# A change to a kernel

A Trainium2 kernel in raw Bass. Each change is traced through the code before it is run; then its result is given, and at the end why.

## The inputs

From the reference program:

~~~python
kernel_name = 'mk_cond_resid_d1_seqx_r2_6301cc'
_drawn_inputs = setup_inputs
def setup_inputs(seed: int=0):
    np.random.seed(seed)
    _w = jnp.asarray
    def _rec_inputs():
        import jax
        import jax.numpy as jnp
        _rk = jax.random.key(seed)
        x = -0.0002928 + 1 * jax.random.normal(jax.random.fold_in(_rk, 1), (8, 512, 512), jnp.float32)
        _lenS = 512 - jax.random.randint(jax.random.fold_in(_rk, 7), (8,), 0, max(1, 512 // 4) + 1, jnp.int32)
        _lenS2 = 512 - jax.random.randint(jax.random.fold_in(_rk, 8), (8,), 0, max(1, 512 // 4) + 1, jnp.int32)
        cond_1024 = 0.0061147 + 1.02565 * jax.random.normal(jax.random.fold_in(_rk, 11), (8, 512), jnp.float32)
        return (x, cond_1024)
    x, cond_1024 = _rec_inputs()
    def _L0_cond_setup():
        import jax, jax.numpy as jnp
        import numpy as np
        D_MODEL = 512
        NUM_HEADS = 16
        HEAD_DIM = D_MODEL // NUM_HEADS
        def _split_heads(t):
            B, S, _ = t.shape
            return t.reshape(B, S, NUM_HEADS, HEAD_DIM).transpose(0, 2, 1, 3)
        key = jax.random.key(seed)
        ks = jax.random.split(key, 8)
        B, S = (4, 512)
        scale = 1.0 / np.sqrt(D_MODEL)
        return {'x': jax.random.normal(ks[0], (B, S, D_MODEL), jnp.float32), 'tokens': jax.random.normal(ks[1], (B, 1, D_MODEL), jnp.float32), 'Wq': jax.random.normal(ks[2], (D_MODEL, D_MODEL), jnp.float32) * scale, 'bq': jnp.zeros((D_MODEL,), jnp.float32), 'Wk': jax.random.normal(ks[3], (D_MODEL, D_MODEL), jnp.float32) * scale, 'bk': jnp.zeros((D_MODEL,), jnp.float32), 'Wv': jax.random.normal(ks[4], (D_MODEL, D_MODEL), jnp.float32) * scale, 'bv': jnp.zeros((D_MODEL,), jnp.float32)}
    _L0_cond_all = _L0_cond_setup()
    _L0_cond_in = {k: v for k, v in _L0_cond_all.items() if k in ('Wq', 'bq', 'Wk', 'bk', 'Wv', 'bv')}
    del _L0_cond_all
    return {'x': x, 'cond_1024': cond_1024, 'L0_cond_Wq': _L0_cond_in['Wq'], 'L0_cond_bq': _L0_cond_in['bq'], 'L0_cond_Wk': _L0_cond_in['Wk'], 'L0_cond_bk': _L0_cond_in['bk'], 'L0_cond_Wv': _L0_cond_in['Wv'], 'L0_cond_bv': _L0_cond_in['bv']}
def setup_inputs(seed=0):
    import zlib
    import numpy as np
    out = dict(_drawn_inputs(seed))
    spreads = {'L0_cond_bq': (0.0, 0.38), 'L0_cond_bk': (0.0, 0.8), 'L0_cond_bv': (0.0, 0.1)}
    factors = {}
    for name, (base, spread) in spreads.items():
        noise = np.random.default_rng([zlib.crc32(name.encode()), seed]).standard_normal(out[name].shape)
        drawn = base * np.exp(spread * noise) if base else spread * noise
        out[name] = jnp.asarray(drawn.astype(out[name].dtype))
    for name, factor in factors.items():
        out[name] = (out[name] * factor).astype(out[name].dtype)
    return out
~~~

## The kernel

This version passes the check below. Parts that the changes do not touch are left out, as marked.

~~~python
from contextlib import ExitStack
import concourse.bass as bass
from concourse import mybir
F32 = mybir.dt.float32
F32R = mybir.dt.float32r
ALU = mybir.AluOpType
ACT = mybir.ActivationFunctionType
AXX = mybir.AxisListType.X
P = 128
B, S, D = 8, 512, 512
H, HD = 16, 32
KC = D // P
G = B * KC
NSLOT = 3
NB = 2
SLOTS = 16
SCALE = float(HD) ** -0.5
FIN = 4
WARM, WARM_MORE, V_AHEAD, MORE_AT = 4, 2, 7, 22
MAX_LEAD = 9
FIRST_PROJ = (1, 2, 3, 3, 3, 3, 3, 2, 2, 2, 2, 2, 2, 2, 2, 2)
PROJ = (1, 1, 3, 3, 3, 3, 3, 3, 3, 3, 3, 2, 2, 1, 1, 1)
VALUES_AT, TOTALS_BEHIND = 1, 1
TURN_AT = 9
V_AT, X_AT, Q_HI_AT, K_HI_AT = 4, 5, 10, 16
Q_LO_AT, K_LO_AT = 11, 17
FINISH_AT = (1, 1, 1, 1)
SUMS_AT = (4, 6)
EARLY = 7
MAXIMA = ((1, 1, 2, 1, 1, 1, 1, 1, 1, 0, 1, 1, 1, 1, 1, 1),
          (2, 0, 2, 2, 2, 1, 0, 0, 1, 0, 2, 1, 2, 0, 1, 2),
          (0, 2, 2, 2, 2, 1, 1, 0, 1, 1, 1, 0, 2, 0, 1, 2),
          (0, 2, 2, 2, 2, 0, 0, 1, 1, 1, 2, 0, 1, 2, 0, 1),
          (1, 1, 0, 0, 1, 1, 1, 0, 1, 1, 1, 0, 0, 2, 0, 1),
          (1, 1, 1, 1, 0, 1, 0, 1, 1, 0, 0, 0, 0, 0, 0, 0))
EARLY_V_AT, EARLY_Q_HI_AT, EARLY_Q_LO_AT, EARLY_K_HI_AT, EARLY_K_LO_AT = 17, 6, 7, 10, 11
EARLY_PROJ = ((1, 1, 3, 3, 3, 3, 2, 2, 4, 2, 4, 2, 3, 0, 1, 2),
# ... lines 38 to 41 left out
LAST_V_AT = 18
END_VALUES_AT = ((2, 12), (13,), (1, 8))
END_TURN_AT = 2
END_KEY_SUMS_AT = (10, 12)
END_SUMS_AT = 12
POOL_ADDS = 2
END_BANKS = ((1, 4, 3), (2, 12, 4))
LAST_EARLY = (0, 1)
LAST_ORDER = (0, 2, 3)
def cond_attention(nc, xT, condT, wqT, wkT, wvT, biasT, outT):
    with ExitStack() as ctx:
        def sb(name, shape, dt=F32):
            return ctx.enter_context(nc.sbuf_tensor(name, shape, dt))
        def sem(name):
            return ctx.enter_context(nc.semaphore(name))
        Qs = sb("Qs", [P, NSLOT, 4, S], F32R)
        Ks = sb("Ks", [P, NSLOT, 4, S], F32R)
        Pt = sb("Pt", [P, KC, 4, S])
        A = sb("A", [P, 4, S])
        room = nc.sbuf_base
        sb("weights", [P, 6, KC, D])
        after = room + 4 * 4 * KC * D
        Wh = nc.alloc_sbuf_tensor_at("Wh", [P, 2, KC, D], F32R, offset=room)
        Wl = nc.alloc_sbuf_tensor_at("Wl", [P, 2, KC, D], F32R, offset=room + 4 * 2 * KC * D)
        Wvh = nc.alloc_sbuf_tensor_at("Wvh", [P, KC, D], F32R, offset=after)
        Wvl = nc.alloc_sbuf_tensor_at("Wvl", [P, KC, D], F32R, offset=after + 4 * KC * D)
        Pt2 = nc.alloc_sbuf_tensor_at("Pt2", [P, KC, 4, S], F32, offset=room)
        A2 = nc.alloc_sbuf_tensor_at("A2", [P, 4, S], F32, offset=after)
        ends = nc.alloc_sbuf_tensor_at("ends", [P, 4, S], F32, offset=after + 4 * KC * D)
        Xh = sb("Xh", [P, 2, KC, S], F32R)
        Xl = sb("Xl", [P, 2, KC, S], F32R)
        V = sb("V", [P, 2, KC, D])
        xr = sb("xr", [P, 2, S])
        hi = sb("hi", [P, 2, S], F32R)
        lo = sb("lo", [P, 2, S], F32R)
        res = sb("res", [P, S])
        rr = sb("rr", [P, S])
        ot = sb("ot", [P, S])
        rc = sb("rc", [P, 16])
        mf = sb("mf", [P, 2, 16])
        mx = sb("mx", [P, 2, 32], F32R)
        mt = sb("mt", [P, 2, 32])
        ones = sb("ones", [P, HD])
        cT = sb("cT", [P, KC, 32])
        sel = sb("sel", [P, 32])
        part_sums = sb("part_sums", [P, 2, 4, 16])
# ... lines 88 to 90 left out
        bank = [ctx.enter_context(nc.psum_tensor(f"bank{i}", [P, 512], F32)) for i in range(8)]
        MXB = bank[0:2]
        STB = bank[2:4]
        OB = bank[4:6]
        RB = bank[6:8]
# ... lines 96 to 99 left out
        d_x = [sem(f"d_x{i}") for i in range(2)]
# ... lines 101 to 103 left out
        d_res = sem("d_res")
        d_res_last = sem("d_res_last")
        d_out = sem("d_out")
# ... lines 107 to 112 left out
        p_a = sem("p_a")
# ... lines 114 to 116 left out
        a_x = sem("a_x")
        a_hi = sem("a_hi")
        a_v = sem("a_v")
        a_e = sem("a_e")
# ... lines 121 to 126 left out
        v_mx = sem("v_mx")
        v_mt = sem("v_mt")
        v_s = sem("v_s")
        v_f = sem("v_f")
# ... lines 131 to 135 left out
        t_pj = sem("t_pj")
        t_vj = sem("t_vj")
        t_mx = sem("t_mx")
        t_st = sem("t_st")
        t_pv = sem("t_pv")
        t_l = sem("t_l")
        wdram = [wqT, wkT, wvT]
        wraw = [Pt[:, i, :, :] for i in range(3)]
        xraw = Pt[:, 3, :, :]
        part = [rr, ot]
        RANGES = ((0, 1), (1, 2), (2, 4))
        turns = {}
        def ring_bank(use):
            return RB[turns[use] % NB]
        def freed(use):
            kind, g = use
            return {"q": (v_lo, 2 * g + 1), "k": (v_lo, 2 * g + 2), "v": (a_v, g + 1)}[kind]
        def v_bank():
            return ring_bank(("v", G - 1))
        def k_bank():
            return ring_bank(("k", G - 1))
        st_bank_of, st_bank_before, last_use = [], [], [-4, -3, -2, -1]
        for u in range(SLOTS * G):
# ... lines 159 to 165 left out
            last_use[i] = u
        def st_bank(u):
            return (STB + [v_bank(), MXB[1]])[st_bank_of[u]] if u >= SLOTS * (G - 3) else STB[st_bank_of[u]]
        def o_bank(g):
            return {G - 3: k_bank(), G - 2: OB[1], G - 1: OB[0]}[g] if g >= G - 3 else OB[g % 2]
        def sums_bank(g):
            return MXB[0] if g == G - 2 else o_bank(G - 3)
        def hi_part(qk, g):
            return A[:, qk, :].bitcast(F32R) if g == 1 else hi[:, qk, :]
        def lo_part(qk, g):
            return A[:, 2 + qk, :].bitcast(F32R) if g == 1 else lo[:, qk, :]
        def parts_before(g):
            return {0: None, 1: None, 2: 0}.get(g, g - 1)
        def stack_home(g):
            if g < G - 4:
                return g % NSLOT, g // NSLOT + 1
            return (NSLOT, 1) if g == G - 4 else ((g - 4) % NSLOT, (g - 4) // NSLOT + 2)
        def stack_before(g):
            return g - NSLOT if g < G - 4 else g - 4
        def stack_landed(e, qk, g):
            home, n = stack_home(g)
            e.wait_ge(d_st[home][qk], 16 * 3 * n)
        def stacked(qk, g):
            home, _ = stack_home(g)
            return (Xh, Xl)[qk][:, 0, :, :] if home == NSLOT else (Qs, Ks)[qk][:, home, :, :]
        def maxima_at(t, n):
            return 1 if t < G - EARLY else MAXIMA[t - (G - EARLY)][n] if t < G - 1 else 0
        def exponentials(g):
            return Pt2 if g in (G - 3, G - 1) else Pt
        def added_up(g):
            return {G - 4: V[:, 0, :, :], G - 3: A2[:, :, :], G - 1: V[:, 0, :, :]}.get(g, A[:, :, :])
        def res_rows(g):
            i = g - (G - 4)
            return (hi, lo)[i // 2][:, i % 2, :].bitcast(F32) if i >= 0 else res[:, :]
        def out_rows(g):
            return ends[:, g - (G - 4), :] if g >= G - 4 else ot[:, :]
        def st_unit(g, kc, j):
            return SLOTS * g + 4 * kc + j + 1
        def finished(g, i):
            return FIN * g + i
        def due(t, n, at, ahead, first=0):
            g = t - at // SLOTS + ahead
            return g if n == at % SLOTS and first <= g < G else None
        def projected(t, n, at, early_at):
            for g in (t + 3, t + 2):
                slot = at if g < G - EARLY + 3 else early_at
                if 3 <= g < G and SLOTS * (g - 3) + slot == SLOTS * t + n:
                    return g
            return None
        def tensor_program(e):
            order = []
            def take(use):
                turns[use] = len(order)
                order.append(use)
                if len(order) > NB:
                    e.wait_ge(*freed(order[-1 - NB]))
                return ring_bank(use)
            def x_wait(b, kc):
                if b == 0:
                    e.wait_ge(v_x, kc + 1)
                else:
                    e.wait_ge(p_x, KC * (b - 1) + kc + 1)
            def project_qk(qk, g, n):
# ... lines 229 to 235 left out
                if b == 0 and c == 0 and qk == 0 and i < 2:
                    e.wait_ge((a_x, v_x)[i], kc + 1)
                if b >= 1 and c == 0 and qk == 0 and i == 0:
                    x_wait(b, kc)
# ... lines 240 to 244 left out
            def weights_wait(qk, c, i):
                if i == 0:
                    e.wait_ge(a_w, 2 * c + qk + 1)
                elif i == 2 and c < 2:
                    e.wait_ge(v_w, 2 * c + qk + 1)
                elif i == 2:
                    e.wait_ge(p_w, KC + 2 * (c - 2) + qk + 1)
            def warm_up():
                e.wait_ge(v_c, 2)
                for i in range(WARM):
                    e.matmul(MXB[0][:, 0:256], res[:, 0:P], res[:, 0:256], start=True, stop=True)
            def warm_up_more():
                for i in range(WARM_MORE):
                    e.matmul(MXB[0][:, 0:64], res[:, 0:P], res[:, 0:64], start=True, stop=True)
            def condition(qk, i):
                c0, c1 = RANGES[i]
                if qk == 0 and i == 0:
                    e.wait_ge(d_c, 16)
                if i >= 1:
                    e.wait_ge(a_tc, 2 * (i - 1) + qk + 1)
                for c in range(c0, c1):
                    e.wait_ge(d_w[qk][c], 16)
                for kc in range(KC):
                    m = e.matmul(STB[qk][32 * kc:32 * kc + 32, c0 * P:c1 * P], cT[:, kc, :],
                                 wraw[qk][:, c0:c1, kc * P:(kc + 1) * P], start=True, stop=True)
                m.then_inc(t_tc, 1)
            def condition_sum(qk, i):
                c0, c1 = RANGES[i]
                if qk == 0 and i == 0:
                    e.wait_ge(p_sel, 5)
                else:
                    e.wait_ge(v_tb, 2 * i + qk)
                e.wait_ge(a_tc, 2 * i + qk + 1)
                for c in range(c0, c1):
                    m = e.matmul(OB[0][:, (qk * KC + c) * B:(qk * KC + c + 1) * B], part[qk][:, c * P:(c + 1) * P],
                                 sel[:, 0:B], start=True, stop=True)
                m.then_inc(t_tb, 1)
# ... lines 282 to 296 left out
            def project(kind, g, n):
                if kind == "v":
                    project_v(g, n)
                else:
                    project_qk("qk".index(kind), g, n)
# ... lines 302 to 314 left out
            def scores(g, n):
                kc, j = divmod(n, 4)
                q, k = stacked(0, g), stacked(1, g)
                if n == 0:
                    e.wait_ge(d_mr[g % 2], 64 * (g // 2 + 1))
                    if g < NSLOT:
                        e.wait_ge(p_ks, g + 1)
                    if g == G - 4:
                        e.wait_ge(d_ks, 16)
                u = SLOTS * g + n
                if st_bank_before[u] >= 0:
                    e.wait_ge(a_e, st_bank_before[u] + 1)
                elif u < 2:
                    e.wait_ge(a_tc, 5 + u)
                elif st_bank_of[u] == 2:
                    e.wait_ge(a_v, G)
                else:
                    e.wait_ge(v_mx, SLOTS * G)
                e.matmul(st_bank(u)[:, :], k[0:98, j, kc * P:(kc + 1) * P], q[0:98, j, :],
                         start=True, stop=True).then_inc(t_st, 1)
            def values(g, chunks):
                b, c = divmod(g, KC)
                if 0 in chunks:
                    if g == G - 3:
                        e.wait_ge(v_ml, 1)
                    elif g >= G - 2:
                        e.wait_ge(v_f, finished(g - 3, FIN))
                    elif g >= 2:
                        e.wait_ge(v_f, finished(g - 2, FIN))
                if g == 0:
                    e.wait_ge(v_tb, 6)
                for kc in chunks:
                    if c == 0:
                        e.wait_ge(a_v, KC * b + kc + 1)
                    e.wait_ge(a_e, st_unit(g, kc, 3))
                    for j in range(4):
                        h = 4 * c + j
                        m = e.matmul(o_bank(g)[32 * j:32 * j + 32, :], V[:, b % 2, kc, h * HD:(h + 1) * HD],
                                     exponentials(g)[:, kc, j, :], start=(kc == 0), stop=(kc == KC - 1))
                    m.then_inc(t_pv, 1)
            def totals(g, bk):
                e.wait_ge(v_s, 2 * (g + 1))
                for j in range(4):
                    m = e.matmul(bk[32 * j:32 * j + 32, 0:16], sel[:, :], part_sums[:, g % 2, j, :],
                                 start=True, stop=True)
                m.then_inc(t_l, 1)
            def end_totals(g):
                e.wait_ge(v_mx, SLOTS * G)
                e.wait_ge(v_f, finished(g - 1, 1))
                totals(g, MXB[0])
            def last_sums(g, parts):
                for kc in parts:
                    if kc == 0:
                        if g == G - 1:
                            e.wait_ge(v_f, finished(G - 3, FIN))
                            e.wait_ge(v_a, 1)
                        else:
                            e.wait_ge(v_f, finished(G - 3, 1))
                            e.wait_ge(p_a, 3 * g + POOL_ADDS)
                    else:
                        e.wait_ge(a_e, st_unit(g, kc, 3))
                    for j in range(4):
                        m = e.matmul(sums_bank(g)[32 * j:32 * j + 32, :], ones[:, :],
                                     added_up(g)[:, j, :] if kc == 0 else exponentials(g)[:, kc, j, :],
                                     start=(kc == 0), stop=(kc == KC - 1))
                if KC - 1 in parts:
                    m.then_inc(t_l, 1)
            warm_up()
            condition(0, 0)
            warm_up_more()
# ... lines 385 to 420 left out
            for t in range(G):
# ... lines 422 to 424 left out
                    work = [(k, t + 3, n) for k in kinds for n in range(12)]
                    done = 0
                for n in range(SLOTS):
                    scores(t, n)
                    count = 0
                    if t < G - EARLY:
                        count = (PROJ if t else FIRST_PROJ)[n]
                    elif t < G - 2:
                        count = EARLY_PROJ[t - (G - EARLY)][n]
                    todo = work[done:done + count]
                    done += len(todo)
                    for m in range(maxima_at(t, n)):
                        if m > 0:
                            for k, g, p in todo[:1]:
                                project(k, g, p)
                            todo = todo[1:]
                        maxima(u, held)
                        u, held = u + 1, None
                    for k, g, p in todo:
                        project(k, g, p)
                    if i < 0 and n == VALUES_AT and t >= 1:
                        values(t - 1, range(TOTALS_BEHIND))
                        if t >= 2:
                            e.wait_ge(v_mx, u - 1)
                            totals(t - 2, MXB[u % 2])
                            held = t - 2
                        values(t - 1, range(TOTALS_BEHIND, KC))
                    elif i < 0:
                        pass
                    elif i == 0 and n == END_VALUES_AT[i][0]:
                        values(t - 1, (0, 1, 2, 3) if len(END_VALUES_AT[i]) == 1 else (0, 1))
                    elif n == END_VALUES_AT[i][0]:
# ... lines 457 to 467 left out
        def scalar_program(e):
            def w_hi(qk, c):
                e.wait_ge(d_w[qk][c], 16)
                e.activation(Wh[:, qk, c, :], wraw[qk][:, c, :], ACT.Copy).then_inc(a_w, 1)
            def wv_hi(kc):
                e.wait_ge(d_w[2][kc], 16)
                e.activation(Wvh[:, kc, :], wraw[2][:, kc, :], ACT.Copy).then_inc(a_wv, 1)
            def x0_hi(kc):
                e.wait_ge(d_x0[kc], 16)
                e.activation(Xh[:, 0, kc, :], xraw[:, kc, :], ACT.Copy).then_inc(a_x, 1)
            def x_hi(b, kc):
                n = KC * (b - 1) + kc
                e.wait_ge(d_x[n % 2], 16 * (n // 2 + 1))
                if b >= 2 and kc == 0:
                    e.wait_ge(t_pj, 2 * KC * (b - 1))
                    e.wait_ge(t_vj, KC * (b - 1))
                e.activation(Xh[:, b % 2, kc, :], xr[:, n % 2, :], ACT.Copy).then_inc(a_x, 1)
            def copy_part(qk, i):
                c0, c1 = RANGES[i]
                e.wait_ge(t_tc, 2 * i + qk + 1)
                e.activation(part[qk][:, c0 * P:c1 * P], STB[qk][:, c0 * P:c1 * P], ACT.Copy).then_inc(a_tc, 1)
            def qk_hi(qk, g):
                b, c = divmod(g, KC)
                e.wait_ge(t_pj, 2 * g + qk + 1)
                if b == 0:
                    e.wait_ge(v_tb, 2 * min(c, 2) + qk + 1)
                if (before := parts_before(g)) is not None:
                    stack_landed(e, qk, before)
                e.activation(hi_part(qk, g), ring_bank(("qk"[qk], g))[:, :], ACT.Identity,
                             bias=tb[:, qk, c, b:b + 1]).then_inc(a_hi, 1)
            def v_copy(g):
                b, c = divmod(g, KC)
                e.wait_ge(t_vj, g + 1)
                if b >= 2 and c == 0:
                    e.wait_ge(t_pv, KC * KC * (b - 1))
                e.activation(V[:, b % 2, c, :], ring_bank(("v", g))[:, :], ACT.Copy).then_inc(a_v, 1)
            def exps(g, n):
                kc, j = divmod(n, 4)
                u = SLOTS * g + n
                if n == 0 and g == G - 3:
                    e.wait_ge(t_pj, 2 * G)
                elif j == 0 and g >= 1 and g != G - 3:
                    before = g - 1 if g < G - 3 else g - 2
                    e.wait_ge(t_pv, KC * before + kc + 1)
                    e.wait_ge(p_a, 3 * before + max(kc, 1))
                e.wait_ge(t_st, u + 1)
                e.activation(exponentials(g)[:, kc, j, :], st_bank(u)[:, :], ACT.Exp, scale=SCALE).then_inc(a_e, 1)
            e.wait_ge(v_c, 1)
            e.dma_start(cT[:, :, 0:B], condT).then_inc(d_c, 16)
            x0_hi(0)
            w_hi(0, 0)
            x0_hi(1)
            copy_part(0, 0)
# ... lines 521 to 549 left out
            for t in range(G):
                for n in range(SLOTS):
                    exps(t, n)
                    if (g := projected(t, n, V_AT, EARLY_V_AT)) is not None and g < G - 1:
                        v_copy(g)
                    if SLOTS * t + n == SLOTS * (G - 4) + LAST_V_AT:
                        v_copy(G - 1)
                    if (g := due(t, n, X_AT, 3, 3)) is not None and g + KC < G:
                        x_hi(g // KC + 1, g % KC)
                    if (g := projected(t, n, Q_HI_AT, EARLY_Q_HI_AT)) is not None:
                        qk_hi(0, g)
                    if (g := projected(t, n, K_HI_AT, EARLY_K_HI_AT)) is not None:
                        qk_hi(1, g)
        def vector_program(e):
            def w_lo(qk, c):
                e.wait_ge(a_w, 2 * c + qk + 1)
                e.tensor_tensor(Wl[:, qk, c, :], wraw[qk][:, c, :], Wh[:, qk, c, :].bitcast(F32),
                                ALU.subtract).then_inc(v_w, 1)
            def x0_lo(kc):
                e.wait_ge(a_x, kc + 1)
                e.tensor_tensor(Xl[:, 0, kc, :], xraw[:, kc, :], Xh[:, 0, kc, :].bitcast(F32),
                                ALU.subtract).then_inc(v_x, 1)
            def bias(qk, i):
                c0, c1 = RANGES[i]
                e.wait_ge(t_tb, 2 * i + qk + 1)
                if i == 0 and qk == 0:
                    e.wait_ge(v_b2, 1)
                e.tensor_tensor(tb[:, qk, c0:c1, :],
                                OB[0][:, (qk * KC + c0) * B:(qk * KC + c1) * B].rearrange("p (c b) -> p c b", b=B),
                                b2[:, qk, c0:c1].unsqueeze(2).to_broadcast([P, c1 - c0, B]), ALU.add).then_inc(v_tb, 1)
            def qk_lo(qk, g):
                b, c = divmod(g, KC)
                e.wait_ge(a_hi, 2 * g + qk + 1)
                if (before := parts_before(g)) is not None:
                    stack_landed(e, qk, before)
                e.scalar_tensor_tensor(lo_part(qk, g), ring_bank(("qk"[qk], g))[:, :], tb[:, qk, c, b:b + 1],
                                       hi_part(qk, g).bitcast(F32), ALU.add, ALU.subtract).then_inc(v_lo, 1)
            def row_maxima(u):
                g, m = divmod(u, SLOTS)
                qc, j = divmod(m, 4)
                if m == 0 and g >= 2:
                    e.wait_ge(p_ml, g - 1)
                to = k_bank() if g == G - 1 else mf[:, g % 2, :]
                e.wait_ge(t_mx, u + 1)
                e.reduce_max(to[:, 4 * j + qc:4 * j + qc + 1], MXB[u % 2][:, :], AXX).then_inc(v_mx, 1)
            def last_parts():
                e.wait_ge(v_mx, SLOTS * G)
                e.wait_ge(v_mt, G - 2)
                m, g = k_bank()[:, 0:16], G - 1
                e.tensor_copy(mx[:, g % 2, 0:16], m).then_inc(v_mh, 1)
                e.wait_ge(v_mh, 1)
                e.tensor_tensor(mx[:, g % 2, 16:32], m, mx[:, g % 2, 0:16].bitcast(F32),
                                ALU.subtract).then_inc(v_ml, 1)
            def maxima_turned(g):
                if g < G - 1:
                    e.wait_ge(p_ml, g + 1)
                else:
                    e.wait_ge(v_ml, 1)
                if g >= 2:
                    e.wait_ge(d_mr[g % 2], 64 * (g // 2))
                e.transpose(mt[:, g % 2, :], mx[:, g % 2, :].bitcast(F32)).then_inc(v_mt, 1)
            def key_sums(g, i):
                if i == 0:
                    e.wait_ge(p_a, 3 * (g + 1))
                    if g >= 2:
                        e.wait_ge(t_l, g - 1)
                e.tensor_reduce(part_sums[:, g % 2, 2 * i:2 * i + 2, :].rearrange("p j n -> p (j n)"),
                                added_up(g)[:, 2 * i:2 * i + 2, :].rearrange("p j (n i) -> p (j n) i", i=32), AXX, ALU.add,
                                apply_transpose=True).then_inc(v_s, 1)
            def sums_inverted(g, bk):
                e.wait_ge(t_l, g + 1)
                if g >= 1:
                    e.wait_ge(v_f, finished(g - 1, FIN))
                e.reciprocal(rc[:, :], bk[:, 0:16]).then_inc(v_f, 1)
            def last_sums_inverted(g):
                e.wait_ge(t_l, g + 1)
                e.wait_ge(v_f, finished(g - 1, FIN))
                e.transpose(rr[:, :], sums_bank(g)[:, :]).then_inc(v_s, 1)
                e.wait_ge(v_s, g + G - 1)
                e.reciprocal(rc[:, :], rr[:, :].rearrange("p (n i) -> p n i", i=32)[:, :, 0]).then_inc(v_f, 1)
            def add_first():
                e.wait_ge(v_s, 2 * (G - 3))
                e.wait_ge(a_e, st_unit(G - 1, 1, 3))
                e.tensor_tensor(added_up(G - 1), Pt2[:, 0, :, :], Pt2[:, 1, :, :], ALU.add).then_inc(v_a, 1)
            def inverse_turned(g):
                e.wait_ge(v_f, finished(g, 1))
                e.transpose(rr[:, :].rearrange("p (n i) -> p n i", i=32),
                            rc[:, :].unsqueeze(2).to_broadcast([P, 16, 32])).then_inc(v_f, 1)
            def normalised(g):
                O = o_bank(g)
                e.wait_ge(v_f, finished(g, 2))
                e.wait_ge(t_pv, KC * (g + 1))
                e.tensor_tensor(O[:, :], O[:, :], rr[:, :], ALU.mult).then_inc(v_f, 1)
            def added(g):
                O = o_bank(g)
                c = g % KC
                e.wait_ge(v_f, finished(g, 3))
                if g < G - 4:
                    e.wait_ge(d_res, 16 * (g + 1))
                else:
                    e.wait_ge(d_res_last, 64)
                if 1 <= g < G - 4:
                    e.wait_ge(d_out, 16 * g)
                e.scalar_tensor_tensor(out_rows(g), O[:, :], bqk[:, 2, c:c + 1], res_rows(g),
                                       ALU.add, ALU.add).then_inc(v_f, 1)
            e.memset(cT[:, :, :], 0.0).then_inc(v_c, 1)
            e.memset(res[:, 0:256], 0.0).then_inc(v_c, 1)
            e.memset(ones[:, :], 1.0).then_inc(v_c, 1)
            x0_lo(0)
# ... lines 659 to 664 left out
            e.wait_ge(d_b, 16)
            e.tensor_tensor(b2[:, :, :], bqk[:, 0:2, :], bqk[:, 0:2, :], ALU.add).then_inc(v_b2, 1)
            for g in (0, 1):
                for qk in (0, 1):
# ... lines 669 to 679 left out
            for t in range(G - 1):
# ... lines 681 to 683 left out
                for n in range(SLOTS):
                    for _ in range(maxima_at(t, n)):
                        row_maxima(u)
                        u += 1
                    if t < G - 2 and (g := due(t, n, TURN_AT if t < G - 3 else END_TURN_AT, 1, 1)) is not None:
                        maxima_turned(g)
                    if (g := projected(t, n, Q_LO_AT, EARLY_Q_LO_AT)) is not None:
                        qk_lo(0, g)
                    if t < G - 3 and (g := due(t, n, FINISH_AT[0], -2)) is not None:
                        sums_inverted(g, MXB[u % 2])
                    if t < G - 3 and (g := due(t, n, FINISH_AT[1], -2)) is not None:
                        inverse_turned(g)
                    if t < G - 3 and (g := due(t, n, FINISH_AT[2], -2)) is not None:
                        normalised(g)
                    if t < G - 3 and (g := due(t, n, FINISH_AT[3], -2)) is not None:
                        added(g)
                    if (g := projected(t, n, K_LO_AT, EARLY_K_LO_AT)) is not None:
                        qk_lo(1, g)
                    if t < G - 2 and (g := due(t, n, sums_at[0], -1)) is not None:
                        key_sums(g, 0)
                    if t < G - 2 and (g := due(t, n, sums_at[1], -1)) is not None:
                        key_sums(g, 1)
            def finish(g):
                sums_inverted(g, MXB[0])
                inverse_turned(g)
                normalised(g)
                added(g)
# ... lines 711 to 721 left out
                normalised(g)
                added(g)
        def pool_program(e):
            def x_lo(b, kc):
                n = KC * (b - 1) + kc
                e.wait_ge(a_x, KC + n + 1)
                e.tensor_tensor(Xl[:, b % 2, kc, :], xr[:, n % 2, :], Xh[:, b % 2, kc, :].bitcast(F32),
                                ALU.subtract).then_inc(p_x, 1)
            def parts(g):
                e.wait_ge(v_mx, SLOTS * (g + 1))
                if g >= 2:
                    e.wait_ge(v_mt, g - 1)
                e.tensor_copy(mx[:, g % 2, 0:16], mf[:, g % 2, :]).then_inc(p_mh, 1)
                e.wait_ge(p_mh, g + 1)
                e.tensor_tensor(mx[:, g % 2, 16:32], mf[:, g % 2, :], mx[:, g % 2, 0:16].bitcast(F32),
                                ALU.subtract).then_inc(p_ml, 1)
            def add(g, kc):
# ... lines 739 to 741 left out
                if kc == 1 and g == G - 4:
                    e.wait_ge(t_pv, KC * (G - KC))
                elif kc == 1 and g == G - 3:
                    e.wait_ge(t_vj, G)
                elif kc == 1 and g == G - 2:
                    e.wait_ge(v_s, 2 * (G - 4))
                elif kc == 1 and g >= 1:
                    e.wait_ge(v_s, 2 * g)
                if kc > 1:
                    e.wait_ge(p_a, 3 * g + kc - 1)
                e.wait_ge(a_e, st_unit(g, kc, 3))
                sums, ex = added_up(g), exponentials(g)
                e.tensor_tensor(sums, ex[:, 0, :, :] if kc == 1 else sums, ex[:, kc, :, :], ALU.add).then_inc(p_a, 1)
            e.memset(sel[:, :], 0.0).then_inc(p_sel, 1)
            for j in range(4):
                e.wait_ge(p_sel, j + 1)
                e.affine_select(out=sel[:, :], in_=sel[:, :], compare_op=ALU.not_equal, fill=1.0, base=-32 * j,
                                pattern=[[-1, 32]], channel_multiplier=1).then_inc(p_sel, 1)
            e.wait_ge(p_sel, 5)
# ... lines 761 to 792 left out
        def sync_program(e):
            def w(i, n):
                e.dma_start(wraw[i][:, n, :], wdram[i][n]).then_inc(d_w[i][n], 16)
            def load_x0(kc):
                e.dma_start(xraw[:, kc, :], xT[0, kc * P:(kc + 1) * P, :]).then_inc(d_x0[kc], 16)
            def stack(qk, g):
                sl, _ = stack_home(g)
                dst = stacked(qk, g)
                if g >= NSLOT and g != G - 4 and qk == 0:
                    e.wait_ge(t_st, SLOTS * (stack_before(g) + 1))
                e.wait_ge(a_hi, 2 * g + qk + 1)
                for r in ((0, 1), (0, 2))[qk]:
                    e.dma_start(dst[r:96:3, :, :].bitcast(F32),
                                hi_part(qk, g).bitcast(F32)).then_inc(d_st[sl][qk], 16)
                e.wait_ge(v_lo, 2 * g + qk + 1)
                r = (2, 1)[qk]
                e.dma_start(dst[r:96:3, :, :].bitcast(F32),
                            lo_part(qk, g).bitcast(F32)).then_inc(d_st[sl][qk], 16)
            def maxima_rows(g):
                if g >= NSLOT and g != G - 4:
                    e.wait_ge(t_st, SLOTS * (stack_before(g) + 1))
                e.wait_ge(v_mt, g + 1)
                rows = stacked(0, g)[96:98, :, :].rearrange("h j (q a i) -> h (j q) a i", a=4, i=32)
                for a in range(4):
                    e.dma_start(rows[:, :, a, :].bitcast(F32),
                                mt[32 * a:32 * a + 32, g % 2, :]).then_inc(d_mr[g % 2], 16)
            def load_x(b, kc):
                n = KC * (b - 1) + kc
                if n >= 2:
                    e.wait_ge(p_x, n - 1)
                e.dma_start(xr[:, n % 2, :], xT[b, kc * P:(kc + 1) * P, :]).then_inc(d_x[n % 2], 16)
            def load_res(g):
                b, c = divmod(g, KC)
                if g >= G - 4:
                    for qk in (0, 1):
                        stack_landed(e, qk, G - 1)
                elif g >= 1:
                    e.wait_ge(v_f, finished(g - 1, FIN))
                e.dma_start(res_rows(g), xT[b, c * P:(c + 1) * P, :]).then_inc(d_res if g < G - 4 else d_res_last, 16)
            def store(g):
                b, c = divmod(g, KC)
                e.wait_ge(v_f, finished(g, FIN))
                e.dma_start(outT[b, c * P:(c + 1) * P, :], out_rows(g)).then_inc(d_out, 16)
            load_x0(0)
            w(0, 0)
# ... lines 838 to 856 left out
            stack(0, 2)
            stack(1, 2)
            for t in range(G - 3):
                b, kc = divmod(t + 3, KC)
                if b + 1 < B and t >= 1:
                    load_x(b + 1, kc)
                if t >= 2:
                    load_res(t - 2)
                if 1 <= t <= G - EARLY:
                    stack(0, t + 2)
                    stack(1, t + 2)
                if t >= 2:
                    store(t - 2)
                if t == G - EARLY:
                    e.wait_ge(t_pj, 2 * (G - KC))
                    e.wait_ge(t_vj, G - KC)
                    e.dma_start(Xl[96:98, 0, :, :].bitcast(F32), Ks[96:98, 0, :, :].bitcast(F32)).then_inc(d_ks, 16)
                if t >= G - EARLY:
                    stack(0, t + 3)
                maxima_rows(t + 1)
                if t >= G - EARLY:
                    stack(1, t + 3)
            load_res(G - 5)
            maxima_rows(G - 2)
            for g in range(G - 4, G):
                load_res(g)
            maxima_rows(G - 1)
            for g in range(G - 5, G):
                store(g)
            e.wait_ge(d_out, 16 * G)
        block = ctx.enter_context(nc.Block())
        @block.tensor
        def _(e):
            tensor_program(e)
        @block.scalar
        def _(e):
            scalar_program(e)
        @block.vector
        def _(e):
            vector_program(e)
        @block.gpsimd
        def _(e):
            pool_program(e)
        @block.sync
        def _(e):
            sync_program(e)
def kernel(x, cond_1024, L0_cond_Wq, L0_cond_bq, L0_cond_Wk, L0_cond_bk, L0_cond_Wv, L0_cond_bv):
# ... lines 904 to 906 left out
    def rows(a):
        return np.ascontiguousarray(np.asarray(a))
    def heads_inner(a):
        a = np.asarray(a)
        return a.reshape(KC, 4, HD, -1).transpose(0, 2, 1, 3).reshape(a.shape)
    def chunks(a):
        return a.reshape(KC, P, KC, P).transpose(2, 1, 0, 3).reshape(KC, P, D)
# ... lines 914 to 923 left out
    args = [nc.dram_tensor(n, a.shape, mybir.dt.from_np(a.dtype), kind="ExternalInput").ap()
            for n, a in arrays.items()]
    out = nc.dram_tensor("outT", (B, D, S), F32, kind="ExternalOutput").ap()
# ... lines 927 to 930 left out
~~~

## The check

Each version is built for the chip and then run in the instruction-level simulator with its race detector on. The run must end, and the outputs must be finite and agree with the reference within bounds. A version can fail by a data race, a semaphore race, a deadlock, NaN or inf, wrong values, a read of memory that it has not written, or a refusal by the build. The simulator fills memory that was never written with NaN and refuses most reads of bytes that still belong to an earlier tile.

## Change 1, to the kernel above

~~~diff
--- before.py
+++ after.py
@@ -17,14 +17,22 @@
 SCALE = float(HD) ** -0.5
 FIN = 4
 WARM, WARM_MORE, V_AHEAD, MORE_AT = 4, 2, 7, 22
+RING = 5
+TOTALS = (((-1,), 1), ((0, 1), 0), ((2,), 1), ((3,), 1))
+FINISH_LATE = 6
 MAX_LEAD = 9
 FIRST_PROJ = (1, 2, 3, 3, 3, 3, 3, 2, 2, 2, 2, 2, 2, 2, 2, 2)
-PROJ = (1, 1, 3, 3, 3, 3, 3, 3, 3, 3, 3, 2, 2, 1, 1, 1)
+PROJ = ((1, 1, 3, 3, 3, 3, 3, 3, 2, 2, 2, 2, 2, 2, 2, 2),
+        (1, 1, 1, 1, 1, 1, 3, 3, 3, 3, 3, 3, 3, 3, 3, 3),
+        (3, 3, 3, 2, 2, 1, 1, 1, 1, 1, 3, 3, 3, 3, 3, 3),
+        (3, 3, 3, 3, 3, 3, 3, 2, 2, 1, 1, 1, 1, 1, 3, 3),
+        (3, 3, 3, 3, 3, 3, 3, 2, 2, 2, 2, 2, 2, 1, 1, 1))
 VALUES_AT, TOTALS_BEHIND = 1, 1
 TURN_AT = 9
-V_AT, X_AT, Q_HI_AT, K_HI_AT = 4, 5, 10, 16
-Q_LO_AT, K_LO_AT = 11, 17
-FINISH_AT = (1, 1, 1, 1)
+V_AT = (4, 7, 4, 3, 3)
+Q_HI_AT = (10, 12, 12, 9, 9)
+K_HI_AT, K_LO_AT = 16, 17
+FINISH_AT = 1
 SUMS_AT = (4, 6)
 EARLY = 7
 MAXIMA = ((1, 1, 2, 1, 1, 1, 1, 1, 1, 0, 1, 1, 1, 1, 1, 1),
@@ -56,7 +64,7 @@
             return ctx.enter_context(nc.semaphore(name))
         Qs = sb("Qs", [P, NSLOT, 4, S], F32R)
         Ks = sb("Ks", [P, NSLOT, 4, S], F32R)
-        Pt = sb("Pt", [P, KC, 4, S])
+        Pt = sb("Pt", [P, RING, 4, S])
         A = sb("A", [P, 4, S])
         room = nc.sbuf_base
         sb("weights", [P, 6, KC, D])
@@ -69,14 +77,15 @@
         A2 = nc.alloc_sbuf_tensor_at("A2", [P, 4, S], F32, offset=after)
         ends = nc.alloc_sbuf_tensor_at("ends", [P, 4, S], F32, offset=after + 4 * KC * D)
         Xh = sb("Xh", [P, 2, KC, S], F32R)
-        Xl = sb("Xl", [P, 2, KC, S], F32R)
+        room = nc.sbuf_base
+        sb("x_room", [P, 2, KC, S])
+        Xl = nc.alloc_sbuf_tensor_at("Xl", [P, 2, KC, S], F32R, offset=room)
+        xr = nc.alloc_sbuf_tensor_at("xr", [P, 2, KC, S], F32, offset=room)
         V = sb("V", [P, 2, KC, D])
-        xr = sb("xr", [P, 2, S])
         hi = sb("hi", [P, 2, S], F32R)
         lo = sb("lo", [P, 2, S], F32R)
         res = sb("res", [P, S])
         rr = sb("rr", [P, S])
-        ot = sb("ot", [P, S])
         rc = sb("rc", [P, 16])
         mf = sb("mf", [P, 2, 16])
         mx = sb("mx", [P, 2, 32], F32R)
@@ -142,7 +151,7 @@
         wdram = [wqT, wkT, wvT]
         wraw = [Pt[:, i, :, :] for i in range(3)]
         xraw = Pt[:, 3, :, :]
-        part = [rr, ot]
+        part = [rr, res]
         RANGES = ((0, 1), (1, 2), (2, 4))
         turns = {}
         def ring_bank(use):
@@ -190,15 +199,27 @@
             return (Xh, Xl)[qk][:, 0, :, :] if home == NSLOT else (Qs, Ks)[qk][:, home, :, :]
         def maxima_at(t, n):
             return 1 if t < G - EARLY else MAXIMA[t - (G - EARLY)][n] if t < G - 1 else 0
-        def exponentials(g):
-            return Pt2 if g in (G - 3, G - 1) else Pt
+        chunk_home, chunk_before, home_last = {}, {}, {}
+        for g in range(G):
+            for kc in range(KC):
+                home = (g in (G - 3, G - 1), (KC * g + kc) % RING if g < G - EARLY else kc)
+                chunk_home[g, kc] = home
+                chunk_before[g, kc] = home_last.get(home)
+                home_last[home] = (g, kc)
+        def exponentials(g, kc):
+            late, i = chunk_home[g, kc]
+            return (Pt2 if late else Pt)[:, i, :, :]
+        bursts = {RING * KC * (i + 1) + 1: i for i in range(KC * (G - EARLY) // RING)}
+        def burst_totals(i):
+            groups, behind = TOTALS[i % 4]
+            return [5 * (i // 4) + g for g in groups if 5 * (i // 4) + g >= 0], behind
         def added_up(g):
             return {G - 4: V[:, 0, :, :], G - 3: A2[:, :, :], G - 1: V[:, 0, :, :]}.get(g, A[:, :, :])
         def res_rows(g):
             i = g - (G - 4)
             return (hi, lo)[i // 2][:, i % 2, :].bitcast(F32) if i >= 0 else res[:, :]
         def out_rows(g):
-            return ends[:, g - (G - 4), :] if g >= G - 4 else ot[:, :]
+            return ends[:, g - (G - 4), :] if g >= G - 4 else res[:, :]
         def st_unit(g, kc, j):
             return SLOTS * g + 4 * kc + j + 1
         def finished(g, i):
@@ -208,7 +229,7 @@
             return g if n == at % SLOTS and first <= g < G else None
         def projected(t, n, at, early_at):
             for g in (t + 3, t + 2):
-                slot = at if g < G - EARLY + 3 else early_at
+                slot = at[(g - 3) % 5] if g < G - EARLY + 3 else early_at
                 if 3 <= g < G and SLOTS * (g - 3) + slot == SLOTS * t + n:
                     return g
             return None
@@ -350,12 +371,12 @@
                     for j in range(4):
                         h = 4 * c + j
                         m = e.matmul(o_bank(g)[32 * j:32 * j + 32, :], V[:, b % 2, kc, h * HD:(h + 1) * HD],
-                                     exponentials(g)[:, kc, j, :], start=(kc == 0), stop=(kc == KC - 1))
+                                     exponentials(g, kc)[:, j, :], start=(kc == 0), stop=(kc == KC - 1))
                     m.then_inc(t_pv, 1)
-            def totals(g, bk):
+            def totals(g, bk, i=0):
                 e.wait_ge(v_s, 2 * (g + 1))
                 for j in range(4):
-                    m = e.matmul(bk[32 * j:32 * j + 32, 0:16], sel[:, :], part_sums[:, g % 2, j, :],
+                    m = e.matmul(bk[32 * j:32 * j + 32, 16 * i:16 * i + 16], sel[:, :], part_sums[:, g % 2, j, :],
                                  start=True, stop=True)
                 m.then_inc(t_l, 1)
             def end_totals(g):
@@ -375,7 +396,7 @@
                         e.wait_ge(a_e, st_unit(g, kc, 3))
                     for j in range(4):
                         m = e.matmul(sums_bank(g)[32 * j:32 * j + 32, :], ones[:, :],
-                                     added_up(g)[:, j, :] if kc == 0 else exponentials(g)[:, kc, j, :],
+                                     added_up(g)[:, j, :] if kc == 0 else exponentials(g, kc)[:, j, :],
                                      start=(kc == 0), stop=(kc == KC - 1))
                 if KC - 1 in parts:
                     m.then_inc(t_l, 1)
@@ -428,7 +449,7 @@
                     scores(t, n)
                     count = 0
                     if t < G - EARLY:
-                        count = (PROJ if t else FIRST_PROJ)[n]
+                        count = (PROJ[t % 5] if t else FIRST_PROJ)[n]
                     elif t < G - 2:
                         count = EARLY_PROJ[t - (G - EARLY)][n]
                     todo = work[done:done + count]
@@ -442,12 +463,22 @@
                         u, held = u + 1, None
                     for k, g, p in todo:
                         project(k, g, p)
-                    if i < 0 and n == VALUES_AT and t >= 1:
+                    if SLOTS * t + n in bursts:
+                        k = bursts[SLOTS * t + n]
+                        groups, behind = burst_totals(k)
+                        for c in range(RING):
+                            if c == behind and groups:
+                                e.wait_ge(v_mx, u - 1)
+                                for p, g in enumerate(groups):
+                                    totals(g, MXB[u % 2], p)
+                                held = groups[-1]
+                            g, kc = divmod(RING * k + c, KC)
+                            values(g, (kc,))
+                    elif i < 0 and t > G - EARLY and n == VALUES_AT:
                         values(t - 1, range(TOTALS_BEHIND))
-                        if t >= 2:
-                            e.wait_ge(v_mx, u - 1)
-                            totals(t - 2, MXB[u % 2])
-                            held = t - 2
+                        e.wait_ge(v_mx, u - 1)
+                        totals(t - 2, MXB[u % 2])
+                        held = t - 2
                         values(t - 1, range(TOTALS_BEHIND, KC))
                     elif i < 0:
                         pass
@@ -481,7 +512,7 @@
                 if b >= 2 and kc == 0:
                     e.wait_ge(t_pj, 2 * KC * (b - 1))
                     e.wait_ge(t_vj, KC * (b - 1))
-                e.activation(Xh[:, b % 2, kc, :], xr[:, n % 2, :], ACT.Copy).then_inc(a_x, 1)
+                e.activation(Xh[:, b % 2, kc, :], xr[:, b % 2, kc, :], ACT.Copy).then_inc(a_x, 1)
             def copy_part(qk, i):
                 c0, c1 = RANGES[i]
                 e.wait_ge(t_tc, 2 * i + qk + 1)
@@ -506,12 +537,11 @@
                 u = SLOTS * g + n
                 if n == 0 and g == G - 3:
                     e.wait_ge(t_pj, 2 * G)
-                elif j == 0 and g >= 1 and g != G - 3:
-                    before = g - 1 if g < G - 3 else g - 2
-                    e.wait_ge(t_pv, KC * before + kc + 1)
-                    e.wait_ge(p_a, 3 * before + max(kc, 1))
+                elif j == 0 and (before := chunk_before[g, kc]) is not None:
+                    e.wait_ge(t_pv, KC * before[0] + before[1] + 1)
+                    e.wait_ge(p_a, 3 * before[0] + max(before[1], 1))
                 e.wait_ge(t_st, u + 1)
-                e.activation(exponentials(g)[:, kc, j, :], st_bank(u)[:, :], ACT.Exp, scale=SCALE).then_inc(a_e, 1)
+                e.activation(exponentials(g, kc)[:, j, :], st_bank(u)[:, :], ACT.Exp, scale=SCALE).then_inc(a_e, 1)
             e.wait_ge(v_c, 1)
             e.dma_start(cT[:, :, 0:B], condT).then_inc(d_c, 16)
             x0_hi(0)
@@ -554,11 +584,11 @@
                         v_copy(g)
                     if SLOTS * t + n == SLOTS * (G - 4) + LAST_V_AT:
                         v_copy(G - 1)
-                    if (g := due(t, n, X_AT, 3, 3)) is not None and g + KC < G:
+                    if t < G - 3 and n == (V_AT[t % 5]) + 1 and (g := t + 3) + KC < G:
                         x_hi(g // KC + 1, g % KC)
                     if (g := projected(t, n, Q_HI_AT, EARLY_Q_HI_AT)) is not None:
                         qk_hi(0, g)
-                    if (g := projected(t, n, K_HI_AT, EARLY_K_HI_AT)) is not None:
+                    if (g := projected(t, n, (K_HI_AT,) * 5, EARLY_K_HI_AT)) is not None:
                         qk_hi(1, g)
         def vector_program(e):
             def w_lo(qk, c):
@@ -616,11 +646,11 @@
                 e.tensor_reduce(part_sums[:, g % 2, 2 * i:2 * i + 2, :].rearrange("p j n -> p (j n)"),
                                 added_up(g)[:, 2 * i:2 * i + 2, :].rearrange("p j (n i) -> p (j n) i", i=32), AXX, ALU.add,
                                 apply_transpose=True).then_inc(v_s, 1)
-            def sums_inverted(g, bk):
-                e.wait_ge(t_l, g + 1)
+            def sums_inverted(g, bk, i=0, last=None):
+                e.wait_ge(t_l, (g if last is None else last) + 1)
                 if g >= 1:
                     e.wait_ge(v_f, finished(g - 1, FIN))
-                e.reciprocal(rc[:, :], bk[:, 0:16]).then_inc(v_f, 1)
+                e.reciprocal(rc[:, :], bk[:, 16 * i:16 * i + 16]).then_inc(v_f, 1)
             def last_sums_inverted(g):
                 e.wait_ge(t_l, g + 1)
                 e.wait_ge(v_f, finished(g - 1, FIN))
@@ -648,8 +678,6 @@
                     e.wait_ge(d_res, 16 * (g + 1))
                 else:
                     e.wait_ge(d_res_last, 64)
-                if 1 <= g < G - 4:
-                    e.wait_ge(d_out, 16 * g)
                 e.scalar_tensor_tensor(out_rows(g), O[:, :], bqk[:, 2, c:c + 1], res_rows(g),
                                        ALU.add, ALU.add).then_inc(v_f, 1)
             e.memset(cT[:, :, :], 0.0).then_inc(v_c, 1)
@@ -687,17 +715,24 @@
                         u += 1
                     if t < G - 2 and (g := due(t, n, TURN_AT if t < G - 3 else END_TURN_AT, 1, 1)) is not None:
                         maxima_turned(g)
-                    if (g := projected(t, n, Q_LO_AT, EARLY_Q_LO_AT)) is not None:
+                    if (g := projected(t, n, [at + 1 for at in Q_HI_AT], EARLY_Q_LO_AT)) is not None:
                         qk_lo(0, g)
-                    if t < G - 3 and (g := due(t, n, FINISH_AT[0], -2)) is not None:
-                        sums_inverted(g, MXB[u % 2])
-                    if t < G - 3 and (g := due(t, n, FINISH_AT[1], -2)) is not None:
-                        inverse_turned(g)
-                    if t < G - 3 and (g := due(t, n, FINISH_AT[2], -2)) is not None:
-                        normalised(g)
-                    if t < G - 3 and (g := due(t, n, FINISH_AT[3], -2)) is not None:
-                        added(g)
-                    if (g := projected(t, n, K_LO_AT, EARLY_K_LO_AT)) is not None:
+                    if SLOTS * t + n in bursts:
+                        groups, _ = burst_totals(bursts[SLOTS * t + n])
+                        for p, g in enumerate(groups):
+                            sums_inverted(g, MXB[u % 2], p, groups[-1])
+                            inverse_turned(g)
+                            normalised(g)
+                            if p == 0:
+                                added(g)
+                    if t % 5 == 3 and t < G - EARLY and n == FINISH_LATE:
+                        added(t - 2)
+                    if G - EARLY < t < G - 3 and n == FINISH_AT:
+                        sums_inverted(t - 2, MXB[u % 2])
+                        inverse_turned(t - 2)
+                        normalised(t - 2)
+                        added(t - 2)
+                    if (g := projected(t, n, (K_LO_AT,) * 5, EARLY_K_LO_AT)) is not None:
                         qk_lo(1, g)
                     if t < G - 2 and (g := due(t, n, sums_at[0], -1)) is not None:
                         key_sums(g, 0)
@@ -725,7 +760,7 @@
             def x_lo(b, kc):
                 n = KC * (b - 1) + kc
                 e.wait_ge(a_x, KC + n + 1)
-                e.tensor_tensor(Xl[:, b % 2, kc, :], xr[:, n % 2, :], Xh[:, b % 2, kc, :].bitcast(F32),
+                e.tensor_tensor(Xl[:, b % 2, kc, :], xr[:, b % 2, kc, :], Xh[:, b % 2, kc, :].bitcast(F32),
                                 ALU.subtract).then_inc(p_x, 1)
             def parts(g):
                 e.wait_ge(v_mx, SLOTS * (g + 1))
@@ -750,8 +785,8 @@
                 if kc > 1:
                     e.wait_ge(p_a, 3 * g + kc - 1)
                 e.wait_ge(a_e, st_unit(g, kc, 3))
-                sums, ex = added_up(g), exponentials(g)
-                e.tensor_tensor(sums, ex[:, 0, :, :] if kc == 1 else sums, ex[:, kc, :, :], ALU.add).then_inc(p_a, 1)
+                sums = added_up(g)
+                e.tensor_tensor(sums, exponentials(g, 0) if kc == 1 else sums, exponentials(g, kc), ALU.add).then_inc(p_a, 1)
             e.memset(sel[:, :], 0.0).then_inc(p_sel, 1)
             for j in range(4):
                 e.wait_ge(p_sel, j + 1)
@@ -820,14 +855,18 @@
                 n = KC * (b - 1) + kc
                 if n >= 2:
                     e.wait_ge(p_x, n - 1)
-                e.dma_start(xr[:, n % 2, :], xT[b, kc * P:(kc + 1) * P, :]).then_inc(d_x[n % 2], 16)
+                if b >= 2 and kc == 0:
+                    e.wait_ge(t_pj, 2 * KC * (b - 1))
+                    e.wait_ge(t_vj, KC * (b - 1))
+                e.dma_start(xr[:, b % 2, kc, :],
+                            xT[b, kc * P:(kc + 1) * P, :]).then_inc(d_x[n % 2], 16)
             def load_res(g):
                 b, c = divmod(g, KC)
                 if g >= G - 4:
                     for qk in (0, 1):
                         stack_landed(e, qk, G - 1)
                 elif g >= 1:
-                    e.wait_ge(v_f, finished(g - 1, FIN))
+                    e.wait_ge(d_out, 16 * g)
                 e.dma_start(res_rows(g), xT[b, c * P:(c + 1) * P, :]).then_inc(d_res if g < G - 4 else d_res_last, 16)
             def store(g):
                 b, c = divmod(g, KC)
@@ -860,12 +899,12 @@
                 b, kc = divmod(t + 3, KC)
                 if b + 1 < B and t >= 1:
                     load_x(b + 1, kc)
-                if t >= 2:
+                if 2 <= t <= G - EARLY and t % 5 in (0, 2, 3) or t > G - EARLY + 1:
                     load_res(t - 2)
                 if 1 <= t <= G - EARLY:
                     stack(0, t + 2)
                     stack(1, t + 2)
-                if t >= 2:
+                if t >= 2 and t % 5 != 2 or t > G - EARLY:
                     store(t - 2)
                 if t == G - EARLY:
                     e.wait_ge(t_pj, 2 * (G - KC))
@@ -874,6 +913,10 @@
                 if t >= G - EARLY:
                     stack(0, t + 3)
                 maxima_rows(t + 1)
+                if t % 5 == 2 and t <= G - EARLY:
+                    store(t - 2)
+                elif t % 5 in (0, 3) and 3 <= t <= G - EARLY:
+                    load_res(t - 1)
                 if t >= G - EARLY:
                     stack(1, t + 3)
             load_res(G - 5)
~~~

### Trace

1. Hunks in order.
- Constants: RING=5, TOTALS, FINISH_LATE; five PROJ rows; V_AT and Q_HI_AT per t%5; FINISH_AT=1.
- Pt gets five chunks, `xr` is placed on Xl, `ot` goes, `part[1]` becomes res.
- chunk_home, chunk_before, bursts, burst_totals; out_rows(g<28)=res; projected indexes by (g-3)%5.
- Tensor: exponentials(g, kc), totals at columns 16*i, bursts of five value chunks.
- Scalar: x_hi reads the new xr, exps waits through chunk_before, x_hi slot V_AT+1.
- Vector: sums_inverted offset and `last`, d_out wait removed, finishes follow bursts.
- Pool: x_lo in place, add by chunk.
- Sync: load_x waits t_pj/t_vj, load_res waits d_out, reordered loads and stores.

2. Space per partition. Qs+Ks 49152, Pt 40960, A 8192, weights 49152, Xh 16384, x_room 16384, V 16384, hi+lo 8192, res+rr 4096: 208896. Small tensors printed (rc, mf, mx, mt, ones, cT, sel, part_sums): 1984, giving 210880. tb, bqk and b2, by their indexing, need about 336. That is near 211216 against 208 KiB = 212992, which the Trainium skill gives as roughly the usable size. It fits by about 1.7 KiB.

3. xr on Xl: does a load overwrite a live Xl? load_x(b, 0), b>=2, waits `t_pj >= 2*KC*(b-1)` and `t_vj >= KC*(b-1)`. For b=2 that is 8 and 4, all of batch 0; later kc follow in sync's issue order. Slot 1 for b=1 has no earlier reader. x_hi reads xr, increments a_x, and x_lo subtracts in place over identical addresses, so each element is read before being replaced. d_x[n%2] has one load in flight, since load n waits p_x >= n-1.
Can sync stall for ever? At t=1 it waits for groups through 3=t+2, projected in tensor's trip 0. Generally group t+2 is finished in trip t-1, whose stacks were issued earlier. Closed.

4. res as part[1]. copy_part(1,0) writes res after t_tc>=2, and tensor waited v_c>=2 first; the printed warm-ups precede condition(1,0) in the PE queue, whose matmuls complete in order. Lines 385-420 are left out, so any later use of res there is not visible. The first load_res(0), at sync t=2, comes after stack(1,2), whose a_hi=6 needs v_tb>=6, hence t_tb 6. The condition_sum reads are done.

5. In-place output in res. load_res(g) waits d_out 16*g, so store(g-1) has read res. added(g) waits d_res 16*(g+1), store(g) waits finished(g,4). The removed d_out wait in added is thereby covered.
Once each? t=2: load 0, store 0; t=3: load 1, store 1, load 2; t=4: store 2; t=5: load 3, store 3, load 4; t=6: store 4; t=7: load 5. At the end t=25: load 23, store 23, load 24; t=26: store 24; t=27: load 25, store 25; t=28: load 26, store 26; then load_res(27). No gap or repeat.

6. Chunk ring. g<25 gives 100 chunks, homes 0..4. (1,0) has home 4 with no predecessor; (1,1) has home 0, before (0,0), waits t_pv>=1 and p_a>=1, the add that reads chunk 0. (25,0) takes home 0 after (23,3): t_pv>=96, p_a>=72. (29,kc) is the first in Pt2, guarded by t_pj 2*G; (30,kc) follows (28,kc), (31,kc) follows (29,kc). Closed.

7. Bursts fall at slots 21, 41, ..., 401: (t%5,n) = (1,5), (2,9), (3,13), (0,1). Scalar stops at unit 20(i+1) until the burst; does tensor need scalar first? scores(20(i+1)+1) needs only a_e for unit 20(i+1)-1 or before. For the projections, each PROJ row sums to 36. The kinds order is in left-out lines; the slots fit v, q, k.
Row 0: v ends slot 5, q slot 9. Row 1: before the burst 6 items, v ends 7, q 11. Row 2: v ends 4, q 11, k begins 12 after the burst at 9. Rows 3 and 4: v ends 3, q within 8, k begins in 8 after v_copy at 3. In row 3 scalar stops at 12, past Q_HI=9. No projection before a burst needs a bank freed behind the stopped unit.

8. Totals order: i=0 gives none, i=1 gives 0 and 1, i=2 gives 2, i=3 gives 3, i=4 gives 4, i=5 gives 5 and 6, i=19 gives 23; t=26 gives 24. `c == behind and groups` handles the empty list.
key_sums(g) waits t_l>=g-1: for g=5 at t=6 slot 4, totals(3) was at t=5 slot 1; for g=2 at t=3, totals(0) was at t=2 slot 9. totals(1) at t=2 slot 9 needs key_sums(1) of slots 4 and 6. Closed.

9. Two totals share a bank: columns 0:16 and 16:32, both start=True. The Trainium skill says first_mm clears bits, not data, and nothing accumulates here. Vector's `last` waits for both before reading, so no engine pair meets in the bank. held=groups[-1], the last one read. The body of maxima is left out, so its use of held is not visible.

10. Output banks and the wait cycle, at t=2 slot 9. The burst does (1,1),(1,2),(1,3),(2,0),(2,1). values(2,0) waits finished(0,4). Vector's block does group 0 fully: t_l>=2 came before c=0, t_pv>=4 from burst 0, d_res from load_res(0) at the top of sync's trip. Group 1 needs t_pv>=8, which arrives at c=2. Its added comes at t=3 slot 6, with load_res(1) behind store(0), which follows maxima_rows(3), turned at t=2 slot 9. values(3,0) at t=3 slot 13 waits finished(1,4), done by then.
At t=6 slot 5, values(6,0) waits finished(4,4); totals(4) precede c=1, and load_res(4) was issued in sync's t=5 behind store(3), finished at t=5 slot 1.
One question stays: maxima_turned(3) at slot 9 needs pool parts(3). If pool placed add(2,2) before it, a cycle would form; pool's loop is left out, and it is not guessed at.

11. Reuse of V: v_copy(4b) waits t_pv>=16(b-1), group t-2 complete. For t=5 that is group 3, done at slot 1 before V_AT=4; for t=9, group 7, done in trip 8. Closed.

12. Hand-over at t=25: burst i=19 does chunks 95..99; t=26..28 do values(t-1), totals(t-2), matched by vector's `G - EARLY < t < G - 3`. Both engines count u alike by maxima_at, so MXB[u % 2] agrees.

13. Weighing. No printed line gives a race, a bad operand or a cycle. The riskiest access is the DMA into xr over Xl, closed by load_x's new t_pj and t_vj waits; next is res in place, closed by load_res's d_out wait. Remaining doubt lies in pool's hidden order (a hang) and the thin space margin. The forecast is a pass.

Verdict before the run: it passes the check (chance of passing: 83 in 100).

### Result

The version passed the check.

## Why change 1 passed

A near version failed with a data race:

~~~text
RaceCondition: Single-core race (core 0)
WRITE(res) without proper synchronization with prior op WRITE(res) that updates d_res to 400, but this WRITE only waited on d_res >= 384. Both are SDMA packets (numbered per (queue, engine) ring, over the whole run, in the order their producers registered them): prior is packets on HWDGE queue of SP (qSPDynamicHW) engines 0,1,2,3,4,5,6,7,8,9,10,11,12,13,14,15 (#373 on engine 0); current is packets on HWDGE queue of SP (qSPDynamicHW) engines 0,1,2,3,4,5,6,7,8,9,10,11,12,13,14,15 (#377 on engine 0): same ring (engine 0), but no packet from #373 up to (not including) #377 carries DMB or WB, and a [cut]
[cut]
~~~

From that version to this one:

~~~diff
--- before.py
+++ after.py
@@ -900,7 +900,5 @@
                 if b + 1 < B and t >= 1:
                     load_x(b + 1, kc)
-                if t >= 2 and (t % 5 in (0, 2) or t > G - EARLY):
-                    load_res(t - 2)
-                elif t >= 2 and t % 5 == 3:
+                if 2 <= t <= G - EARLY and t % 5 in (0, 2, 3) or t > G - EARLY + 1:
                     load_res(t - 2)
                 if 1 <= t <= G - EARLY:
~~~

The easiest place to break is the schedule of `load_res` calls, because one group can now be loaded at two places in a sync trip. At t=25, `load_res(t - 2)` loads group 23, and the later `elif t % 5 in (0, 3) and 3 <= t <= G - EARLY` loads group 24. Trip 26 must therefore load nothing, which `t > G - EARLY + 1` ensures; group 25 follows at t=27.

The near version had `t > G - EARLY`, so t=26 called `load_res(24)` again. Both calls wait only `d_out` >= 384. That reaches back through `store(23)` and `added(23)` to `d_res` >= 384, while the first load of group 24 raises `d_res` to 400. Those are exactly the message's two numbers: two writes of `res`, the second not waiting for the first.

The deciding rule is in the message, and the Trainium skill's page on DMA agrees: of two DMAs on one queue, the second's write is not ordered after the first's write without a wait on the first one's semaphore, or on something ordered after it.

With one load per group, `e.wait_ge(d_out, 16 * g)` guards each reuse of `res`: store g-1 has landed, hence `added(g-1)` and load g-1 are done.

On a chip. No chip run of this version is shown, and a pass in the simulator leaves that open.

The trace in hindsight. The forecast was right. Step 5 decided it: it listed the calls, "t=25: load 23, store 23, load 24; t=26: store 24; t=27: load 25", and found "No gap or repeat", which is the point where the near version failed. Step 13 named the load into `xr` as the riskiest access and put `res` second; the near run shows that the load schedule of `res` was the fragile part. The result settles, for the simulator, the doubts about the order in pool's hidden loop (step 10), the hidden body of `maxima` (step 9), `kinds` (step 7), hidden uses of `res` (step 4) and the space margin (step 2), all of which rested on left-out lines.

To carry over. When a change moves loads of a reused buffer to irregular places in a loop, list the group of every call across the switch to the tail schedule and check that each group is loaded exactly once. The write of a second load on the same queue is not ordered behind the write of the first unless it waits for that load's own semaphore value, or for something ordered after it.
